# A change to a kernel

A Trainium2 kernel in Tile. Each change is traced through the code before it is run; then its result is given, and at the end why.

## The inputs

From the reference program:

~~~python
kernel_name = 'mk_seq_postln_d1_jaxref_r4_43dfb8'
~~~

The reference program's inputs, by name, type and shape:

~~~text
L0_attn_x: float32 [8, 1024, 256]
L0_attn_Wq: float32 [256, 1024]
L0_attn_bq: float32 [1024]
L0_attn_Wk: float32 [256, 1024]
L0_attn_bk: float32 [1024]
L0_attn_Wv: float32 [256, 1024]
L0_attn_bv: float32 [1024]
L0_attn_Wo: float32 [1024, 256]
L0_attn_bo: float32 [256]
L0_ffn_in_proj_w: float32 [768, 256]
L0_ffn_in_proj_b: float32 [768]
L0_ffn_out_proj_w: float32 [256, 256]
L0_ffn_out_proj_b: float32 [256]
L0_ffn_ln1_g: float32 [256]
L0_ffn_ln1_b: float32 [256]
L0_ffn_ln2_g: float32 [256]
L0_ffn_ln2_b: float32 [256]
L0_ffn_wg: float32 [256, 8]
L0_ffn_w1: float32 [8, 256, 1024]
L0_ffn_b1: float32 [8, 1024]
L0_ffn_w2: float32 [8, 1024, 256]
L0_ffn_b2: float32 [8, 256]
~~~

## The kernel

This version passes the check below. Parts that the changes do not touch are left out, as marked.

~~~python
from contextlib import ExitStack
import concourse.bass as bass
import concourse.tile as tile
from concourse import mybir
from concourse.masks import make_identity, make_upper_triangular
from concourse._compat import with_exitstack
FP = mybir.dt.float32
BF = mybir.dt.bfloat16
I32 = mybir.dt.int32
ET = mybir.EngineType
AF = mybir.ActivationFunctionType
ALU = mybir.AluOpType
AX = mybir.AxisListType
PSUM = bass.MemoryType.PSUM
P = 128
D = 256
DC = D // P
H1, C1 = 16, 64
HID = H1 * C1
L, N = 8, 1024
NT = L * N // P
NJ = N // P
# ... lines 23 to 25 left out
PB = P // L
HW2 = 64
RW = 2 * D + 1
EARLY = 2
# ... lines 30 to 32 left out
def fused_kernel(ctx: ExitStack, tc: tile.TileContext, a: dict, out: bass.AP):
    nc = tc.nc
    const = ctx.enter_context(tc.tile_pool(name="const", bufs=1))
    small = ctx.enter_context(tc.tile_pool(name="small", bufs=4))
    ident = const.tile([P, P], FP, name="ident")
    make_identity(nc, ident)
# ... lines 39 to 44 left out
    def norm_scalars(r, rs=None):
# ... lines 46 to 51 left out
        if rs is None:
# ... lines 53 to 55 left out
    both = ctx.enter_context(tc.tile_pool(name="both", bufs=1))
    share = {
        "wk": both.tile([P, DC, HID], FP, name="wk"),
        "wq": both.tile([P, DC, HID], FP, name="wq"),
        "wv": both.tile([P, DC, HID], FP, name="wv"),
        "bias": both.tile([P, 2, HID + 4 * E], FP, name="bias"),
        "V": both.tile([P, 2, H1, 4, 32], FP, name="V0"),
        "R": both.tile([P, 4, 8, C1], FP, name="R0"),
        "bqk": both.tile([P, 4], FP, name="bqk"),
        "in_b_v": both.tile([P, D + E], FP, name="row_in_b_v"),
        "wg": both.tile([P, DC, E], FP, name="wg"),
        "ww": both.tile([P, DC, 3, E], FP, name="ww"),
        "wrow": both.tile([P, 2, E], FP, name="wrow"),
        "mean": both.tile([P, E], FP, name="mean"),
        **{n: both.tile([P, DC], FP, name=f"col_{n}") for n in ("ln1_g", "ln1_b", "out_b")},
        "rep": both.tile([P, L, PB], BF, name="rep"),
        "other": both.tile([P, L, PB], BF, name="other"),
    }
    view = {
        "wi": share["wk"][:, :, : 3 * D + E],
        "x": [
            share["wq"].rearrange("p c (l d) -> p (c l) d", d=D),
            share["R"].rearrange("p c h i -> p (c h i)").rearrange("p (l d) -> p l d", d=D),
        ],
        "xT": share["wv"].rearrange("p c (b l n) -> p c b l n", l=L, n=PB),
        "qk": share["V"].rearrange("p j h u c -> p (j h u c)").rearrange("p (c w n) -> p c w n", c=DC, w=2),
# ... lines 82 to 85 left out
    V = matrix(share["V"], "j h u c")
    view["experts"] = [
        [matrix(share["wk"], "c f"), matrix(share["wq"], "c f")],
        [matrix(share["wv"], "c f"), matrix(share["bias"], "k f")[:, :FC, :]],
        [V[:, :FC, :], V[:, FC:, :]],
    ]
    phase_a(tc, a, ident, x1_d, norm_scalars, share, view)
# ... lines 93 to 102 left out
    phase_b(tc, a, ident, x1_d, rows_d, lg_d, keep, norm_scalars, share, view)
    phase_c(tc, a, ident, rows_d, keep, out, view)
# ... lines 105 to 123 left out
    nc.gpsimd.memset(new("quarter", [P, 1]), 0.25 * EPS)
def phase_a(tc, a, ident, x1_d, norm_scalars, share, view):
    nc = tc.nc
    G = 4
    NR = 4
    T0, TC = 352, 320
    own = slice(T0, T0 + TC)
    nb = TC // 32
    levels = {
# ... lines 133 to 139 stand in the diff
    whole = {0: both_heads, 1: last_heads, 2: tuple((h, 1, 32, True) for h in range(4))}
    plan = {
        0: whole,
        1: {0: both_heads, 2: ((0, 1, 32, True), (2, 0, 32, False), (3, 0, 32, False))},
        2: {
            1: ((2, 0, 32, False), (3, 0, 64, True)),
            2: ((0, 0, 32, False), (1, 0, 32, False), (2, 1, 32, True), (3, 1, 32, True)),
        },
        3: whole,
# ... lines 149 to 151 left out
    slot = {c: s for s, c in enumerate(chunk)}
    with (
        tc.tile_pool(name="aw", bufs=1) as wp,
        tc.tile_pool(name="ax", bufs=2) as xp,
        tc.tile_pool(name="aone", bufs=1) as op,
        tc.tile_pool(name="atok", bufs=2) as tp,
        tc.tile_pool(name="apair", bufs=3, space=PSUM) as pq,
        tc.tile_pool(name="aps", bufs=1, space=PSUM) as pps,
        tc.manual_schedule(),
    ):
# ... lines 162 to 180 left out
        for to, of, n in ((0, 0, 2), (2, 5, 3), (5, 2, 3)):
            nc.scalar.dma_start(bv[:, to : to + n], bv_c[:, of : of + n], allow_slow_non_contiguous=True)
# ... lines 183 to 193 left out
        )
        for u in range(4):
            r = slice(32 * u, 32 * u + 32)
            nc.vector.tensor_copy(sel[r], ident[r, None, r].to_broadcast([32, 4, 32]))
            nc.vector.tensor_copy(late[r], tri[r, r])
        HH = HID // 2
        lim = {}
        for n, big in (("hi", 3e38), ("lo", -3e38)):
            lim[n] = wp.tile([P, HH], BF, name=f"lim_{n}")
# ... lines 203 to 209 stand in the diff
        )
        nc.vector.tensor_scalar(minus, minus, odd, -1.0, ALU.mult, ALU.mult)
        NV = 2 * H1 - TC // C1
        Rs, Ls, Vs = [], [], []
        for i in range(2):
            Ls.append(wp.tile([P, 16, 4, 32], FP, name=f"L{i}"))
            R = wp.tile([P, 4, 8, C1], FP, name=f"R{i}") if i else share["R"]
            nc.gpsimd.memset(R, 0.0)
            Rs.append(R)
            V = wp.tile([P, NV, 4, 32], FP, name=f"V{i}") if i else share["V"].rearrange("p j h u c -> p (j h) u c")[:, :NV]
            nc.gpsimd.memset(V, 0.0)
            for aa in range(4):
                nc.gpsimd.memset(V[32 * aa : 32 * aa + 32, :, :, 8 * aa + 4 : 8 * aa + 5], 1.0)
            Vs.append(V)
        def preset(i):
            nc.vector.tensor_copy(Ls[i], minus[:, None, :, None].to_broadcast([P, 16, 4, 32]))
        preset(0)
        event = wp.tile([1, 1], FP, name="event")
        wait = mybir.DependencyInfo(mybir.DependencyClass.Sync, mybir.DependencyReason.DATA)
        nd = wp.tile([P, 2, HID], FP, name="nd")
        Ss = [wp.tile([P, 4, 2 * G, C1], FP, name=f"S{i}") for i in range(2)]
        nc.gpsimd.memset(Ss[0][:, :, 2 * G - 2 :, 0:32], 0.0)
        nc.gpsimd.memset(Ss[1][:, :, :3, 0:32], 0.0)
        part = {w: wp.tile([P, 2, TC // 2], FP, name=f"part{w}") for w in (16, 8, 4, 2, 1)}
# ... lines 234 to 239 stand in the diff
            k = state["k", t]
            cols = slice(half * 512, half * 512 + 512)
            ps = pps.tile([P, 512], FP, name="ps")
            for c in range(DC):
                nc.tensor.matmul(ps, xT_of[t][:, c, :], w["k"][:, c, cols], start=c == 0, stop=c == DC - 1)
            nc.vector.tensor_tensor(k[:, cols], ps, bias["k"][:, cols], ALU.add)
        def proj_v(t, half):
            if half == 0:
                state["vT", t] = op.tile([P, HID // P, P], FP, name="vT")
            vT = state["vT", t]
            ps = pps.tile([P, 512], FP, name="ps")
            for i in range(4):
                ch = 4 * half + i
# ... lines 253 to 260 left out
            nc.vector.tensor_tensor(
                vT[:, 4 * half : 4 * half + 4, :],
                ps.rearrange("p (i t) -> p i t", i=4),
                bv[:, 4 * half : 4 * half + 4, None].to_broadcast([P, 4, P]),
                ALU.add,
            )
        def spread_v(t, ww, half):
            src = state["vT", t].rearrange("p i (w u a b) -> p i w u a b", w=2, u=4, a=4)
            for qd in (2 * half, 2 * half + 1):
# ... lines 270 to 278 stand in the diff
            cols = slice(half * 512, half * 512 + 512)
            ps = pps.tile([P, 512], FP, name="ps")
            for c in range(DC):
                nc.tensor.matmul(ps, xT_of[t][:, c, :], w["q"][:, c, cols], start=c == 0, stop=c == DC - 1)
            nc.vector.scalar_tensor_tensor(
                qm[:, 0, cols], ps, C1**-0.5, bias["q"][:, cols], ALU.mult, ALU.add
            )
        def extrema(t, half):
            if half == 0:
                state["qm", t] = xp.tile([P, 2, HID], FP, name="qm")
            k = state["k", t]
            cols = slice(half * HH, half * HH + HH)
# ... lines 291 to 324 stand in the diff
        def gather(r):
            one = nc.gpsimd.memset(event, 0.0)
            for _, dma in state["moved"]:
                tc.add_manual_dep(one.ins, dma.ins.name, wait, reason="operands")
            state["ready", r % 2] = one, state["moved"]
        def scores(t, c, which):
            r = c // 2
            R, Lt = Rs[r % 2], Ls[r % 2]
            h0 = (c % 2) * G
            pair = [pq.tile([P, 2, 512], FP, name="pair") for _ in range(2)]
            bank = [pair[u // 2][:, u % 2, :] for u in range(4)]
            work = plan[c % 4][which]
            n = max(w[2] for w in work)
            starts, at = {}, 0
            for h, jb, m, mask in work:
                starts[h] = at
                at += 4 * m
            fill = [starts[w[0]] for w in work if w[3]]
            masked = [w[0] for w in work if w[3]]
            a0, a1 = fill[0], fill[-1] + 4 * n
            for h, jb, m, mask in sorted(work, key=lambda w: w[3]):
                if h == masked[0]:
                    for u in range(4):
                        pr = slice(32 * u, 32 * u + 32)
                        nc.tensor.matmul(
                            bank[u][:, a0:a1].rearrange("p (n i) -> p n i", i=n)[:, :, 0:32],
                            sel[pr].rearrange("p a j -> p (a j)"),
                            late[pr, None, :].to_broadcast([32, (a1 - a0) // n, 32]),
# ... lines 353 to 356 left out
                for u in range(4):
                    pr = slice(32 * u, 32 * u + 32)
                    one = nc.tensor.matmul(
                        bank[u][:, starts[h] : starts[h] + 4 * m].rearrange("p (b i) -> p b i", i=m),
                        Lt[pr, 2 * (h0 + h) + jb].rearrange("p a j -> p (a j)"),
                        R[pr, :, h0 + h, 64 - m :],
# ... lines 363 to 366 left out
                    ready, moved = state["ready", r % 2]
                    tc.add_manual_dep(one.ins, ready.ins.name, wait, reason="operands")
                    for part_, dma in moved:
                        if part_ is None or part_ == u:
                            tc.declare_no_dep(one.ins, dma.ins, reason="waited for by the event")
            es = spare.pop(0)
            for i in range(2):
                nc.scalar.activation(es[i][:, :, :at], pair[i][:, :, :at], AF.Exp)
            state["e", t, c, which] = es, starts
        def sums(t, c, which):
            ww, g = divmod(c, 4)
# ... lines 378 to 383 left out
            for h in heads:
# ... lines 385 to 389 left out
                spans.append((at, width))
                at += 4 * width
                for x, (k, (_, jb, n, _)) in enumerate(todo):
                    e, starts = state["e", t, c, k]
                    for u in range(4):
                        nc.tensor.matmul(
                            dst[32 * u : 32 * u + 32, :, width - n :],
                            Vs[ww][:, H1 * jb + v, u, :],
# ... lines 398 to 402 left out
            last = alone or which == 1 and g not in inner
            if not alone:
                spare.append(state.pop(("e", t, c, which))[0])
            if last:
                spare.append(state.pop(("e", t, c, 2))[0])
# ... lines 408 to 411 left out
            to = G * (g % 2) + heads[0]
            pieces = [(0, 2)] if spans[0][1] == spans[1][1] else [(0, 1), (1, 1)]
            for x, nh in pieces:
                start, width = spans[x]
                nc.scalar.copy(
                    S[:, :, to + x : to + x + nh, C1 - width :].rearrange("p b h i -> p h b i"),
# ... lines 418 to 421 left out
            if last and g % 2 == 1:
                state["back"] = ww, g
                if c != 1:
                    bring_back(t)
        def bring_back(t):
            ww, g = state["back"]
            S, h0 = Ss[g // 2], g * G
            tok = nd[64 * ww : 64 * ww + 64].rearrange("(x b) s f -> x b s f", b=4)
            Sx = S.rearrange("(x b) c h i -> x b c (h i)", b=8)
            cols = slice((h0 - G) * C1, (h0 + G) * C1)
            for b in range(4):
                nc.gpsimd.dma_start(tok[:, b, 0, cols], Sx[:, b, b, :])
            nc.gpsimd.dma_start(nd[64 * ww : 64 * ww + 64, 1, cols], Sx[:, 4])
        def token_v(t, ps):
            for i in range(2):
                nc.tensor.transpose(ps[:, (2 + i) * P : (3 + i) * P], state["vT", t][:, HID // P - 2 + i, :], ident)
            state["vt", t] = op.tile([P, TC], FP, name="vt")
            state["pv", t] = ps
        def token_v_more(t, ps, at):
            for x, (ch, r) in enumerate(((2, slice(96, 128)), (5, slice(0, 32)))):
                nc.tensor.matmul(
                    ps[:, at + 32 * x : at + 32 * x + 32],
                    state["vT", t][:, slot[ch], :],
                    ident[:, r],
# ... lines 446 to 448 left out
        def token_v_more_out(t, ps, at):
            for x in range(2):
                nc.scalar.copy(
                    state["vt", t][:, (TC - 32) * x : (TC - 32) * x + 32], ps[:, at + 32 * x : at + 32 * x + 32]
                )
        def token_v_out(t):
            nc.scalar.copy(state["vt", t][:, 32 : TC - 32], state["pv", t][:, 2 * P :])
        def token_row(row, level, second):
            w, b, nb = level
            if w:
                return row.rearrange("p (b z i) -> p b z i", z=2, i=w)[:, b : b + nb, second, :]
            return row
        def token_tiles(t, n):
            tiles = []
            flat, at = None, 0
            for w, b, nb in levels[n]:
                if w > 1:
                    if flat is None:
                        size = sum(x * x * y for x, _, y in levels[n] if x > 1)
                        flat = (tp if n != "F" else op).tile([P, size], FP, name="s" if n != "F" else "s4")
                    s = flat[:, at : at + nb * w * w].rearrange("p (b i j) -> p b i j", b=nb, i=w)
                    at += nb * w * w
                else:
                    s = part[w][:, 1, :]
                    s = s[:, :, None] if w else s
                tiles.append(s)
            state["s", t, n] = flat, tiles
        def token_scores(t, n):
            token_tiles(t, n)
            for level, s in zip(levels[n], state["s", t, n][1]):
                w = level[0]
                k, q = token_row(state["k", t][:, own], level, 0), token_row(state["qm", t][:, 0, own], level, 1)
# ... lines 481 to 487 stand in the diff
                m = token_row(state["qm", t][:, 1, own], level, 1)
# ... lines 489 to 512 stand in the diff
        def token_sums(t, n):
            for level, s in zip(levels[n], state["s", t, n][1]):
# ... lines 515 to 537 stand in the diff
            state["attT", t] = op.tile([P, HID // P, P], FP, name="attT")
            ps = pq.tile([P, 2, 512], FP, name="pair").rearrange("p a (c t) -> p (a c) t", t=P)
            for c in range(HID // P):
                nc.tensor.transpose(ps[:, c, :], state["att", t][:, c * P : (c + 1) * P], ident)
            nc.scalar.copy(state["attT", t], ps)
        def residual(t):
            xr = op.tile([P, D], FP, name="xr")
            nc.sync.dma_start(xr, x_d[:, t, :])
            state["xr", t] = xr
        def residual_bias(t):
# ... lines 548 to 550 left out
            ps = pps.tile([P, 512], FP, name="ps")
# ... lines 552 to 561 left out
        def output(t, half):
            attT, ps = state["attT", t], state["po", t]
            for c in range(4 * half, 4 * half + 4):
# ... lines 565 to 567 left out
            if half == 1:
# ... lines 569 to 571 left out
        def normal(t):
# ... lines 573 to 590 left out
        def lead_mask():
# ... lines 592 to 594 left out
            for h in range(2):
                r = slice(h * HW2, h * HW2 + PB)
                nc.vector.tensor_copy(rep[r], ident[r, None, r].to_broadcast([PB, L, PB]))
# ... lines 598 to 600 left out
        def lead_logits():
            def column(n):
                return share[n][:, :, None].to_broadcast([P, DC, E])
            ww, wg, mean, wrow = (share[n] for n in ("ww", "wg", "mean", "wrow"))
            ones = share["wk"][:, 0, HID - P :]
            nc.vector.memset(ones, 1.0)
            w = ww[:, :, 0, :]
# ... lines 608 to 612 left out
            nc.vector.tensor_tensor(w, w, mean[:, None, :].to_broadcast([P, DC, E]), ALU.subtract)
            nc.vector.tensor_copy(view["wi"][:, :, 3 * D :], w)
            nc.vector.tensor_tensor(ww[:, :, 1, :], w, column("out_b"), ALU.mult)
            nc.vector.tensor_tensor(ww[:, :, 2, :], wg, column("ln1_b"), ALU.mult)
            for c in range(DC):
                nc.tensor.matmul(
                    ps[:, 1, : 2 * E],
                    ones,
                    ww[:, c, 1:, :].rearrange("p k e -> p (k e)"),
# ... lines 622 to 626 left out
        def lead_turn(k):
            ps = pq.tile([P, 2, 512], FP, name="pair")
            for i in range(4):
                for c in range(DC):
                    n = 2 * (i % 2) + c
                    nc.tensor.transpose(
                        ps[:, i // 2, n * P : (n + 1) * P], view["x"][0][:, 4 * k + i, c * P : (c + 1) * P], ident
# ... lines 634 to 639 left out
        def lead_qk(c, which):
# ... lines 641 to 643 left out
            for half in range(2):
                for d in range(DC):
                    nc.tensor.matmul(
                        ps[:, half, :],
                        view["wi"][:, d, ch * P : (ch + 1) * P],
                        xT[:, d, half * 512 : half * 512 + 512],
# ... lines 650 to 659 left out
        def lead_v(k):
# ... lines 661 to 671 left out
            nc.vector.tensor_tensor(
                view["v"][:, 2 * k : 2 * k + 2, :],
                ps[:, :, : D + E],
                share["in_b_v"][:, None, :].to_broadcast([P, 2, D + E]),
# ... lines 676 to 686 left out
                (lead_v, 0),
                (lead_v, 1),
                (lead_qk, 1, 0),
                (lead_qk, 1, 1),
                (lead_v, 2),
                (lead_v, 3),
            ],
        }
        between = {
# ... lines 696 to 727 stand in the diff
                return
            which, fn, *args = job
            tt = t + {"+": 1, "": 0, "-": -1, "--": -2, "all": 0}[which]
            if 0 <= tt < NT or which == "all":
                fn(tt, *args)
        proj_k(0, 0)
        extrema(0, 0)
        proj_q(0, 0)
        products(0, 0)
        maxima(0, 0)
# ... lines 738 to 742 left out
        proj_v(0, 1)
        spread_v(0, 0, 0)
        spread_v(0, 0, 1)
        token_v(0, pps.tile([P, 512], FP, name="ps"))
        token_v_more(0, state["pv", 0], 0)
        token_v_more_out(0, state["pv", 0], 0)
        token_v_out(0)
        preset(1)
        extrema(0, 1)
# ... lines 752 to 757 stand in the diff
            live, more = t < NT, t + 1 < NT
# ... lines 759 to 766 stand in the diff
                    gather((c + 1) // 2 % 4)
                if live and c % 2 == 0 and c < 6:
                    build(t, c // 2 + 1)
                elif c == 6 and more:
                    build(t + 1, 0)
                if before is not None:
                    sums(*before)
                    before = None
                if c == 6 and t + 2 < NT:
# ... lines 776 to 778 left out
                for job in fill_a.get(c, ()):
                    side(t, job)
                for fn, *args in lead.get((t, c), ()):
# ... lines 782 to 784 left out
                for job in middle.get(c, ()):
                    side(t, job)
                side(t, between.get(c))
# ... lines 788 to 794 left out
                for job in fill_b.get(c, ()):
                    side(t, job)
        normal(NT - 1)
# ... lines 798 to 800 left out
def phase_b(tc, a, ident, x1_d, rows_d, lg_d, keep, norm_scalars, share, view):
    nc = tc.nc
    HW = 64
    B = P // L
    NB = P // B
    with (
        tc.tile_pool(name="bw", bufs=1) as wp,
        tc.tile_pool(name="bgroup", bufs=2) as gp,
        tc.tile_pool(name="bx", bufs=1) as xp,
        tc.tile_pool(name="bwork", bufs=2) as kp,
        tc.tile_pool(name="bsc", bufs=2, space=PSUM) as p2,
        tc.tile_pool(name="bps", bufs=1, space=PSUM) as p1,
        tc.tile_pool(name="bfill", bufs=3, space=PSUM) as pf,
        tc.manual_schedule(),
    ):
        wi, bqk, rep, other = view["wi"], share["bqk"], share["rep"], share["other"]
        ww, wrow = share["ww"], share["wrow"]
        rows = {"in_b_v": share["in_b_v"]}
        for n in ("out_b", "ln1_g", "ln1_b", "ln2_b"):
            rows[n] = wp.tile([P, D + E], FP, name=f"row_{n}")
            nc.scalar.dma_start(rows[n][:, :D], a[n].partition_broadcast(P))
# ... lines 822 to 830 left out
        G = {("x", 0): view["x"][0], ("x", 1): view["x"][1], ("qk", 0): view["qk"], ("v", 0): view["v"]}
# ... lines 832 to 835 left out
        def beside():
            ps = pf.tile([P, 512], FP, name="fill")
            for k in range(DC):
                for c in range(DC):
                    nc.tensor.matmul(
                        ps[:, k * E : (k + 1) * E],
                        outw[:, c, k * P : (k + 1) * P],
                        ww[:, c, 0, :],
# ... lines 844 to 850 left out
        def turn_x(j, l0):
# ... lines 852 to 855 left out
            for l in range(2):
                for c in range(DC):
                    n = 2 * l + c
                    nc.tensor.transpose(
                        ps[:, n * P : (n + 1) * P], G["x", j][:, l0 + l, c * P : (c + 1) * P], ident
                    )
            for l, copy in enumerate((nc.vector.tensor_copy, nc.scalar.copy)):
                copy(
                    G["xT", j][:, :, :, l0 + l, :],
                    ps[:, l * D : (l + 1) * D].rearrange("p (c b n) -> p c b n", c=DC, n=B),
                )
        def project_qk(j, c, which, half):
            xT = G["xT", j].rearrange("p c b l n -> p c (b l n)")
            cols = slice(half * 512, half * 512 + 512)
            ch = which * DC + c
            ps = pf.tile([P, 512], FP, name="fill")
            for d in range(DC):
                nc.tensor.matmul(
                    ps, wi[:, d, ch * P : (ch + 1) * P], xT[:, d, cols], start=d == 0, stop=d == DC - 1
                )
            nc.scalar.activation(
                G["qk", j][:, c, which, cols],
# ... lines 878 to 882 left out
        def project_v(j, b):
# ... lines 884 to 891 left out
            nc.vector.tensor_tensor(G["v", j][:, b, :], ps[:, : D + E], rows["in_b_v"], ALU.add)
            if b == NB - 1:
                move_logits(j)
        def move_logits(j):
            for l in range(L):
                nc.sync.dma_start(
                    lg_d[j].rearrange("(b n) l e -> l n b e", n=B)[l],
                    G["v", j][l * B : (l + 1) * B, :, D:],
# ... lines 900 to 902 left out
        def scores(j, c, ib):
# ... lines 904 to 906 left out
            for h in range(2):
                nc.tensor.matmul(
                    sc[:, h, :].rearrange("p (b k) -> p b k", b=4),
                    rep[prs[h]].rearrange("p l n -> p (l n)"),
                    other[prs[h]].rearrange("p l n -> p (l n)")[:, None, :].to_broadcast([HW, 4, P]),
# ... lines 912 to 915 left out
            for b in range(4):
                cols = slice((4 * ib + b) * P, (4 * ib + b + 1) * P)
                for h in range(2):
                    nc.tensor.matmul(
                        sc[:, h, b * P : (b + 1) * P],
                        qk[prs[h], c, 0, cols],
                        qk[prs[h], c, 1, cols],
# ... lines 923 to 927 left out
            nc.vector.tensor_reduce(mx, sc.rearrange("p h (b k) -> p (h b) k", b=4), AX.X, ALU.max)
# ... lines 929 to 932 left out
        def weights(state, half):
            sc, mx, s, sm = state
            for g in range(4 * half, 4 * half + 4):
                nc.scalar.activation(
                    s[:, g, :],
                    sc[:, g // 4, (g % 4) * P : (g % 4 + 1) * P],
                    AF.Exp,
# ... lines 940 to 942 left out
        def normed(state):
            sc, mx, s, sm = state
            nc.vector.reciprocal(sm, sm)
            nc.vector.tensor_tensor(s, s, sm[:, :, None].to_broadcast([P, 8, P]), ALU.mult)
        def turn_s(state):
            pt, s = state[0], state[2]
            for g in range(8):
                nc.tensor.transpose(pt[:, g // 4, (g % 4) * P : (g % 4 + 1) * P], s[:, g, :], ident)
# ... lines 951 to 953 left out
        def weighted(j, c, ib, sT):
# ... lines 955 to 968 left out
            nc.scalar.copy(
                G["oT", j][:, c, :, 64 * ib : 64 * ib + 64].rearrange("p l (b n) -> p b l n", n=B),
                ps.rearrange("p (b l n) -> p b l n", b=4, n=B),
            )
        def residual(j, l0):
            xb = kp.tile([P, 2, D], FP, name="xb")
            nc.gpsimd.tensor_tensor(
                xb, G["x", j][:, l0 : l0 + 2, :], rows["out_b"][:, None, :D].to_broadcast([P, 2, D]), ALU.add
            )
            G["xb", j, l0] = xb
        def output(j, l):
# ... lines 980 to 993 left out
            scalars.append(norm_scalars(r, G["rs", j][:, l : l + 1]))
        def normal(j, l0):
# ... lines 996 to 998 left out
            for l in range(2):
                mean, rs = sc[l]
                nc.vector.scalar_tensor_tensor(
                    y[:, l, :], r[:, l, :], mean, rows["ln1_g"][:, :D], ALU.subtract, ALU.mult
                )
                nc.vector.scalar_tensor_tensor(
                    y[:, l, :], y[:, l, :], rs, rows["ln1_b"][:, :D], ALU.mult, ALU.add
                )
            nc.gpsimd.tensor_tensor(
                yx[:, :, D:],
                G["x", j][:, l0 : l0 + 2, :],
                rows["ln2_b"][:, None, :D].to_broadcast([P, 2, D]),
# ... lines 1011 to 1013 left out
        def over_experts(v):
            return v[:, :, None].to_broadcast([P, L, E])
        def exps(j):
            lg = G["lg", j]
            nc.vector.tensor_tensor(lg, lg, over_experts(G["rs", j]), ALU.mult)
            nc.vector.tensor_tensor(lg, lg, wrow[:, None, 1, :].to_broadcast([P, L, E]), ALU.add)
            top = kp.tile([P, L], FP, name="top")
            nc.vector.tensor_reduce(top, lg, AX.X, ALU.max)
            nc.vector.tensor_tensor(lg, lg, over_experts(top), ALU.subtract)
            nc.scalar.activation(lg, lg, AF.Exp)
        def choice(j):
            lg = G["lg", j]
            total = kp.tile([P, L], FP, name="total")
            nc.vector.tensor_reduce(total, lg, AX.X, ALU.add)
            nc.vector.reciprocal(total, total)
            nc.vector.tensor_tensor(lg, lg, over_experts(total), ALU.mult)
            gate = kp.tile([P, L, 1], FP, name="gate")
            nc.vector.tensor_reduce(gate[:, :, 0], lg, AX.X, ALU.max)
            nc.sync.dma_start(rows_v[j][:, :, 2 * D :], gate, allow_slow_non_contiguous=True)
            rank = keep["rank"][:, None, :].to_broadcast([P, L, E])
            nc.vector.tensor_tensor(lg, lg, over_experts(gate[:, :, 0]), ALU.is_equal)
            nc.vector.tensor_tensor(lg, lg, rank, ALU.mult)
            nc.vector.tensor_reduce(red_v[:, j], lg, AX.X, ALU.max)
            nc.vector.tensor_tensor(hot_v[:, j], rank, over_experts(red_v[:, j]), ALU.is_equal)
        def load_expert(e, piece, w1=True):
            f0 = piece * 2 * P
            G["we", e, piece] = []
            for n in ("w1", "w2") if w1 else ("w2",):
                w = kp.tile([P, 2, D], FP, name=n)
                src = a["w1T" if n == "w1" else n][e, f0 : f0 + 2 * P, :]
                nc.sync.dma_start(w, src.rearrange("(c p) d -> p c d", p=P))
                G["we", e, piece].append(w)
# ... lines 1046 to 1073 left out
        def fills(j):
# ... lines 1075 to 1078 left out
            X = 0 <= j < E - EARLY
            def put(part, ok, fn, *args):
                if ok:
                    o[part].append((fn, *args))
            last = j == NJ
# ... lines 1084 to 1093 left out
            put(0, X, expert_bias, EARLY + j, 0)
            put(0, N, project_qk, nxt, 0, 0, 0)
            put(0, O, normal, prv, 0)
# ... lines 1097 to 1102 left out
            put(1, O, normal, prv, 2)
            put(1, O, output, prv, 4)
            put(1, X, expert_bias, EARLY + j, 1)
# ... lines 1106 to 1110 left out
            put(2, O, normal, prv, 4)
# ... lines 1112 to 1114 left out
            put(2, X, expert_bias, EARLY + j, 2)
# ... lines 1116 to 1118 left out
            put(2, O and not last, normal, prv, 6)
# ... lines 1120 to 1123 left out
            put(3, X, expert_bias, EARLY + j, 3)
            put(3, N, project_qk, nxt, 1, 1, 0)
            put(3, O, choice, prv)
            put(3, last, normal, prv, 6)
# ... lines 1128 to 1134 left out
        before = None
        for j in range(NJ + 1):
            parts = fills(j)
            for n in range(4):
                work = list(parts[n])
                def some(k):
                    for _ in range(k):
                        if work and not (n == 0 and before and work[0][0] is output):
                            fn, *args = work.pop(0)
                            fn(*args)
                live = 0 <= j < NJ
                e = {(NJ - 1, 1): EARLY, (NJ - 1, 2): EARLY + 2, (NJ, 0): EARLY + 1}.get((j, n))
                if e is not None:
                    for w, name in zip(view["experts"][e % 3], ("w1T", "w2")):
# ... lines 1149 to 1174 left out
def phase_c(tc, a, ident, rows_d, keep, out, view):
    nc = tc.nc
    ST = CAP // P
    Q = 4
    NQ = NT // Q
    with (
        tc.tile_pool(name="cone", bufs=1) as op,
        tc.tile_pool(name="cwork", bufs=4) as kp,
        tc.tile_pool(name="crow", bufs=6) as gp,
        tc.tile_pool(name="cnorm", bufs=3) as np_,
        tc.tile_pool(name="cp", bufs=3, space=PSUM) as pp,
        tc.tile_pool(name="cw", bufs=1, space=PSUM) as pw,
        tc.tile_pool(name="cq", bufs=4, space=PSUM) as pq,
        tc.manual_schedule(),
    ):
        hot, red, first, place = keep["hot"], keep["red"], keep["first"], keep["place"]
        flat = hot.rearrange("p e t -> p (e t)")
# ... lines 1192 to 1196 left out
        wait = mybir.DependencyInfo(mybir.DependencyClass.Sync, mybir.DependencyReason.DATA)
        def load(e, halves=(0, 1), behind=None):
            if 0 in halves:
                ex[e] = view["experts"][e % 3]
            for h in halves:
                fs = slice(h * FC // 2, (h + 1) * FC // 2)
                for w, n in zip(ex[e], ("w1T", "w2")):
                    one = nc.sync.dma_start(w[:, fs, :], a[n][e].rearrange("(c p) d -> p c d", p=P)[:, fs, :])
                    if behind is not None:
                        tc.add_manual_dep(one.ins, behind.ins.name, wait, reason="transfers in turn with the rows")
# ... lines 1207 to 1234 left out
        p_in = pp.tile([P, 512], FP, name="ps")
        nc.tensor.matmul(p_in, keep["before"], flat, start=True, stop=True)
        p_tot = pp.tile([P, 512], FP, name="ps")
        nc.tensor.matmul(p_tot, keep["ones"], flat, start=True, stop=True)
        slot = new("slot")
# ... lines 1240 to 1251 left out
        p_over = pp.tile([P, 512], FP, name="ps")
        nc.tensor.matmul(p_over[:, :NT], keep["before"], over, start=True, stop=True)
# ... lines 1254 to 1300 left out
        K, KD = 8, 2
        p_tok = pq.tile([P, 512], FP, name="pr")
        column = keep["column"]
        for k in range(NT // K):
# ... lines 1305 to 1319 left out
            both = np_.tile([P, K, 2, NT], BF, name="both")
# ... lines 1321 to 1359 left out
        def turned(q, pair):
            g = st["g", q]
            pt = pp.tile([P, 512], FP, name="ps")
            for i in range(2):
                for c in range(DC):
                    n = 2 * i + c
                    last = nc.tensor.transpose(
# ... lines 1367 to 1395 left out
        def spread(q, k, i, row):
            turn = q + 1 + k
            if turn not in moments:
                moments[turn] = kp.tile([P, 2, Q, 2], FP, name="mv"), set()
# ... lines 1400 to 1441 left out
        def normed(k, q):
            src, dst = st["zn"[k], q], np_.tile([P, Q, D], FP, name="no"[k])
# ... lines 1444 to 1455 left out
        def scatter(q, i):
# ... lines 1457 to 1459 left out
            one = nc.gpsimd.indirect_dma_start(
# ... lines 1461 to 1505 left out
    at = {n[len("L0_attn_") :]: x for n, x in v.items() if n.startswith("L0_attn_")}
# ... lines 1507 to 1530 left out
    aps = {
        n[len("in_") :]: nc.dram_tensor(n, w.shape, mybir.dt.from_np(w.dtype), kind="ExternalInput").ap()
        for n, w in arrays.items()
    }
# ... lines 1535 to 1539 left out
~~~

## The check

Each version is built for the chip and then run in the instruction-level simulator with its race detector on. The run must end, and the outputs must be finite and agree with the reference within bounds. A version can fail by a data race, a semaphore race, a deadlock, NaN or inf, wrong values, a read of memory that it has not written, or a refusal by the build. The simulator fills memory that was never written with NaN and refuses most reads of bytes that still belong to an earlier tile. Tile gives a tile its slot at its first write; tiles of one tag take their slots in the order in which the code first writes them, while other ready work may be reordered; a deadlock over slots is found when the kernel is built.

## Change 1, to the kernel above

~~~diff
--- before.py
+++ after.py
@@ -133,7 +133,8 @@
         "A": [(16, 0, nb // 2)],
         "B": [(16, nb // 2, nb // 2)],
         "C": [(8, 0, 2 * nb)],
-        "F": [(4, 0, 4 * nb), (2, 0, 8 * nb), (1, 0, 16 * nb), (0, 0, TC)],
+        "F": [(4, 0, 4 * nb), (2, 0, 8 * nb)],
+        "D": [(1, 0, 16 * nb), (0, 0, TC)],
     }
     both_heads = ((0, 0, 64, True), (1, 0, 64, True))
     last_heads = ((2, 0, 64, True), (3, 0, 64, True))
@@ -203,7 +204,7 @@
             nc.vector.memset(lim[n], big)
             nc.vector.memset(lim[n].rearrange("p (h c) -> p h c", c=C1)[:, :, 0:1], -big)
         odd = wp.tile([P, 1], FP, name="odd")
-        nc.vector.tensor_reduce(odd, ident.rearrange("p (t s) -> p s t", s=2)[:, 1, :], AX.X, ALU.add)
+        nc.vector.tensor_reduce(odd, ident.rearrange("p (t s b) -> p s t b", s=2, b=4)[:, 1], AX.XY, ALU.add)
         minus = wp.tile([P, 4], FP, name="minus")
         nc.vector.tensor_reduce(
             minus, ident.rearrange("p (u a e) -> p a u e", u=4, a=4), AX.XY, ALU.add
@@ -234,6 +235,10 @@
         corner = share["V"].rearrange("p j h u c -> p (j h u c)")[:, NV * P :].rearrange("p (s f) -> p s f", s=2)
         part[0] = corner
         state = {}
+        def shared(one):
+            state["last"] = one
+        def behind(one):
+            tc.add_manual_dep(one.ins, state["last"].ins.name, wait, reason="shared port")
         def proj_k(t, half):
             if half == 0:
                 state["k", t] = xp.tile([P, HID], FP, name="k")
@@ -270,9 +275,11 @@
                 r, at, n = qd // 2, H1 * (qd % 2), 8 - qd % 2 * (2 + qd // 2)
                 V = Vs[ww][:, at + r : at + r + 2 * n - 1 : 2].rearrange("p i u (a b) -> p i u a b", a=4)
                 for aa in range(4):
-                    nc.vector.tensor_copy(
-                        V[32 * aa : 32 * aa + 32, :, :, aa, 0:4],
-                        src[32 * qd : 32 * qd + 32, :n, ww, :, aa, :],
+                    shared(
+                        nc.vector.tensor_copy(
+                            V[32 * aa : 32 * aa + 32, :, :, aa, 0:4],
+                            src[32 * qd : 32 * qd + 32, :n, ww, :, aa, :],
+                        )
                     )
         def proj_q(t, half):
             qm = state["qm", t]
@@ -291,34 +298,33 @@
             hi = state["qm", t][:, 1, cols]
             nc.vector.tensor_tensor_scan(hi, lim["hi"], k[:, cols], 0.0, ALU.min, ALU.max)
             lo = op.tile([P, HH], FP, name="lo")
-            state["scan", t, half] = nc.vector.tensor_tensor_scan(lo, lim["lo"], k[:, cols], 0.0, ALU.max, ALU.min)
+            shared(nc.vector.tensor_tensor_scan(lo, lim["lo"], k[:, cols], 0.0, ALU.max, ALU.min))
             state["lo", t, half] = lo
         def products(t, half):
             qm = state["qm", t]
             cols = slice(half * HH, half * HH + HH)
             hi, lo = qm[:, 1, cols], state["lo", t, half]
-            nc.gpsimd.tensor_tensor(hi, hi, qm[:, 0, cols], ALU.mult)
+            behind(nc.gpsimd.tensor_tensor(hi, hi, qm[:, 0, cols], ALU.mult))
             nc.gpsimd.tensor_tensor(lo, lo, qm[:, 0, cols], ALU.mult)
         def maxima(t, half):
             hi, lo = state["qm", t][:, 1, half * HH : half * HH + HH], state["lo", t, half]
-            nc.vector.tensor_tensor(hi, hi, lo, ALU.max)
+            shared(nc.vector.tensor_tensor(hi, hi, lo, ALU.max))
         def build(t, r):
             ww, g = divmod(r, 2)
             cols = slice(g * 512, g * 512 + 512)
             tok = slice(64 * ww, 64 * ww + 64)
-            R = Rs[r % 2].rearrange("(x b s) c h i -> x b s c (h i)", b=4, s=2)
+            R = Rs[r % 2].rearrange("(y b) c h i -> y b c (h i)", b=4)
             q = state["qm", t][tok].rearrange("(x b) s f -> x b s f", b=4)
             moved = []
             for b in range(4):
-                for s in range(2):
-                    moved.append((None, nc.gpsimd.dma_start(R[:, b, s, b, :], q[:, b, s, cols])))
-            Lt = Ls[r % 2].rearrange("(u a b s) g c j -> u a b s g c j", u=4, a=4, b=4)
+                moved.append((None, nc.gpsimd.dma_start(R[:, b, b, :], q[:, b, :, cols])))
+            Lt = Ls[r % 2].rearrange("(u a s b) g c j -> u a s b g c j", u=4, a=4, s=2)
             k = state["k", t][tok].rearrange("(u a b) (g j) -> u a b g j", u=4, a=4, j=32)
             for u in range(4):
                 for aa in range(4):
-                    queue = nc.scalar if t + r == 0 and aa % 2 else nc.sync
+                    queue = nc.scalar if t + r == 0 and aa % 2 else nc.gpsimd if u == 3 and aa > 1 else nc.sync
                     one = queue.dma_start(
-                        Lt[u, aa, :, 0, :, aa, :], k[u, aa, :, 16 * g : 16 * g + 16, :]
+                        Lt[u, aa, 0, :, :, aa, :], k[u, aa, :, 16 * g : 16 * g + 16, :]
                     )
                     moved.append((u, one))
             state["moved"] = moved
@@ -481,7 +487,7 @@
                 if w > 1:
                     shape = [P, level[2], w, w]
                     k, q = k[:, :, None, :].to_broadcast(shape), q[:, :, :, None].to_broadcast(shape)
-                nc.vector.tensor_tensor(s, k, q, ALU.mult)
+                shared(nc.vector.tensor_tensor(s, k, q, ALU.mult))
         def token_less(t, n):
             for level, s in zip(levels[n], state["s", t, n][1]):
                 w = level[0]
@@ -489,24 +495,29 @@
                 if w > 1:
                     m = m[:, :, :, None].to_broadcast([P, level[2], w, w])
                 one = nc.gpsimd.tensor_tensor(s, s, m, ALU.subtract)
-                if n == "A" and t + 1 < NT:
-                    tc.add_manual_dep(one.ins, state["scan", t + 1, 0].ins.name, wait, reason="behind the scans")
+                if level is levels[n][0]:
+                    behind(one)
         def token_exp(t, n):
             flat, tiles = state["s", t, n]
-            nc.scalar.activation(flat, flat, AF.Exp)
+            if flat is not None:
+                nc.scalar.activation(flat, flat, AF.Exp)
             for level, s in zip(levels[n], tiles):
                 if level[0] < 2:
                     nc.scalar.activation(s, s, AF.Exp)
         def token_weigh(t, n):
-            for level, s in zip(levels[n], state["s", t, n][1]):
+            work = list(zip(levels[n], state["s", t, n][1]))
+            for level, s in work:
+                if level[0] > 1:
+                    nc.vector.tensor_reduce(token_place(level, 1), s, AX.X, ALU.add)
+            for level, s in work:
                 w, b, nb = level
                 v = token_row(state["vt", t], level, 0)
-                if w < 2:
+                if w > 1:
+                    to, v = s, v[:, :, None, :].to_broadcast([P, nb, w, w])
+                else:
                     num = part[w][:, 0, :]
-                    nc.vector.tensor_tensor(num[:, :, None] if w else num, s, v, ALU.mult)
-                    continue
-                nc.vector.tensor_reduce(token_place(level, 1), s, AX.X, ALU.add)
-                nc.vector.tensor_tensor(s, s, v[:, :, None, :].to_broadcast([P, nb, w, w]), ALU.mult)
+                    to = num[:, :, None] if w else num
+                shared(nc.vector.tensor_tensor(to, s, v, ALU.mult))
         def token_place(level, z):
             w, b, nb = level
             return part[w][:, z, :].rearrange("p (b i) -> p b i", i=w)[:, b : b + nb, :]
@@ -515,23 +526,24 @@
                 if level[0] > 1:
                     nc.vector.tensor_reduce(token_place(level, 0), s, AX.X, ALU.add)
         columns = (slice(0, T0), own, slice(T0 + TC, HID))
+        def complete(t):
+            both = nd[:, :, own]
+            nc.vector.tensor_tensor(both, both, corner, ALU.add)
+            for w, p in part.items():
+                if w == 0:
+                    continue
+                rows = both.rearrange("p s (b z i) -> p s b z i", z=2, i=w)[:, :, :, 1, :]
+                shared(
+                    nc.vector.tensor_tensor(rows, rows, p.rearrange("p s (b i) -> p s b i", i=w), ALU.add)
+                )
         def invert(t, n):
             if n == 0:
                 state["att", t] = op.tile([P, HID], FP, name="att")
-            att = state["att", t]
             cols = columns[n]
-            if n == 1:
-                both = nd[:, :, own]
-                nc.vector.tensor_tensor(both, both, corner, ALU.add)
-                for w, p in part.items():
-                    if w == 0:
-                        continue
-                    rows = both.rearrange("p s (b z i) -> p s b z i", z=2, i=w)[:, :, :, 1, :]
-                    nc.vector.tensor_tensor(rows, rows, p.rearrange("p s (b i) -> p s b i", i=w), ALU.add)
-            nc.vector.reciprocal(att[:, cols], nd[:, 1, cols])
+            nc.vector.reciprocal(state["att", t][:, cols], nd[:, 1, cols])
         def divide(t, n):
             att, cols = state["att", t], columns[n]
-            nc.vector.tensor_tensor(att[:, cols], att[:, cols], nd[:, 0, cols], ALU.mult)
+            shared(nc.vector.tensor_tensor(att[:, cols], att[:, cols], nd[:, 0, cols], ALU.mult))
         def store(t):
             nc.sync.dma_start(x1_d[t * P : (t + 1) * P, :], state["x1o", t])
         def turn(t):
@@ -696,32 +708,41 @@
             0: ("+", proj_k, 0), 1: ("+", proj_k, 1), 2: ("+", proj_q, 0), 3: ("+", proj_q, 1),
             4: ("+", proj_v, 0), 5: ("+", proj_v, 1), 6: ("all", output_v), 7: ("all", output_o),
         }
-        head = {
-            1: [("", token_less, "A"), ("", token_less, "B")],
-        }
         fill_a = {
             0: [("", spread_v, 1, 0), ("", spread_v, 1, 1)],
-            1: [("-", invert, 2), ("-", token_sums, "F")],
             2: [("-", residual)],
-            3: [("", bring_back), ("+", products, 0)],
-            5: [("", token_less, "C"), ("+", products, 1), ("-", residual_bias)],
-            6: [("--", normal), ("+", maxima, 1)],
+            3: [("", bring_back)],
+            5: [("-", residual_bias)],
+            6: [("", token_sums, "B"), ("+", token_scores, "A")],
         }
         middle = {
-            1: [("", token_exp, "A")],
-            2: [("", token_exp, "B")],
-            4: [("", token_exp, "F")],
+            0: [("", token_exp, "A")],
+            2: [("", token_exp, "F")],
+            3: [("", token_exp, "B")],
+            4: [("", token_exp, "D")],
             6: [("", token_exp, "C")],
         }
         fill_b = {
-            0: [("+", extrema, 0)],
-            1: [("-", invert, 1), ("-", divide, 1)],
-            2: [("", token_scores, "F"), ("", token_less, "F"), ("", token_weigh, "A"), ("", token_weigh, "B")],
-            3: [("", token_sums, "A"), ("", token_sums, "B"), ("", token_scores, "C"), ("-", divide, 2)],
-            4: [("-", turn), ("+", maxima, 0), ("+", extrema, 1), ("", token_weigh, "F")],
-            5: [("+", spread_v, 0, 0), ("+", spread_v, 0, 1)],
-            6: [("", token_weigh, "C")],
-            7: [("", token_sums, "C"), ("+", token_scores, "A"), ("", invert, 0), ("+", token_scores, "B"), ("", divide, 0)],
+            0: [
+                ("", token_less, "F"), ("", token_less, "B"),
+                ("-", invert, 0), ("-", invert, 2), ("+", extrema, 0),
+            ],
+            1: [("-", complete), ("", token_weigh, "A"), ("", token_scores, "D")],
+            2: [
+                ("+", products, 0), ("", token_less, "D"),
+                ("-", invert, 1), ("", token_sums, "A"), ("-", divide, 0), ("-", divide, 1), ("-", divide, 2),
+            ],
+            3: [("", token_scores, "C"), ("+", maxima, 0), ("+", extrema, 1), ("", token_weigh, "F")],
+            4: [
+                ("-", turn), ("+", products, 1), ("", token_less, "C"),
+                ("", token_sums, "F"), ("", token_weigh, "B"),
+            ],
+            5: [
+                ("+", spread_v, 0, 0), ("+", spread_v, 0, 1), ("+", maxima, 1), ("--", normal),
+                ("", token_weigh, "D"),
+            ],
+            6: [("", token_weigh, "C"), ("+", token_less, "A"), ("", token_sums, "C"), ("+", token_scores, "F")],
+            7: [("+", token_scores, "B")],
         }
         def side(t, job):
             if job is None:
@@ -752,6 +773,8 @@
         products(0, 1)
         maxima(0, 1)
         token_scores(0, "A")
+        token_less(0, "A")
+        token_scores(0, "F")
         token_scores(0, "B")
         before = None
         for t in range(NT + 1):
@@ -759,8 +782,6 @@
             for c in range(8):
                 mixed = c % 4 in inner
                 first = inner[c % 4][0] == 0 if mixed else 0
-                for job in head.get(c, ()):
-                    side(t, job)
                 if live:
                     scores(t, c, 2)
                 if c % 2 == 1 and (live and c < 7 or more):
~~~

### Trace

1. The diff, hunk by hunk.
   - `levels`: "F" keeps widths 4 and 2; a new "D" holds widths 1 and 0.
   - `odd` is reduced over a (t, s, b) split.
   - `shared`/`behind` record a Vector instruction and make a Pool instruction wait for it.
   - `spread_v`, the second scan, `maxima`, the scores, weigh products, `complete` and `divide` are recorded. The first product and the first `token_less` of a group wait.
   - `build`: partition layout of R and L changes, four R DMAs instead of eight, two L DMAs move to Pool.
   - `token_exp` allows `flat` None; `token_weigh` does its reductions first; `complete` is split from `invert`.
   - The job tables move; `head` goes; the prologue adds `token_less(0, "A")` and `token_scores(0, "F")`.

2. Layout: do L, R and `odd` agree? L partition is now 32u + 8a + 4s + b. R uses `(y b)` with b=4, so partition 4y + b, and y = 2x + s gives 8x + 4s + b. `odd` sums ident columns with s=1 in (t s b), so it is 1 where (p // 4) % 2 = 1: partitions 4 to 7, 12 to 15, and so on, which are the s=1 rows. `minus` is nonzero in column a of group 8a, independent of the inner order. Thus `preset` leaves -1 on the s=1 rows and zero on the s=0 rows. Row 4 (b=0, s=1) of L holds -1 and R's row 4 holds `qm` slot 1 of token 0. They match.

3. Does the merged R transfer carry the elements in that order? Source `q[:, b, :, cols]` is [16, 2, 512], destination `R[:, b, b, :]` is [32, 512]; both hold 16384 elements. Source order is x, s, f; destination is y = 2x + s, f. First trip x=0: s=0 goes to y=0 (partition b), s=1 to partition 4+b; last trip x=15, s=1 to y=31, partition 124+b. The partition step is in dim 0 on both sides, as the Trainium skill's DMA page requires for SBUF. The shapes differ in rank, though. Whether the builder takes equal counts with these different ranks remains a small build risk.

4. L transfer: `Lt[u, aa, 0, :, :, aa, :]` is [b 4, g 16, j 32] and k's slice is [4, 16, 32]. It writes s=0 rows 8aa to 8aa+3 of group u, leaving the -1 rows untouched. For u=3 and aa 2, 3 the queue is Pool, except at the first build, where aa=3 goes to scalar. `gather` loops over all `state["moved"]`, adding a Sync wait to the event memset for each, so 4 + 16 = 20 transfers are awaited whichever queue they take. `declare_no_dep` drops only those with `part_` None or equal to u, and the event covers them. The condition on `declare_no_dep` is unchanged.

5. Can `behind` close a cycle? `state["last"]` is always an instruction already written. The first `behind` is in `products(0, 0)`, after `extrema(0, 0)` set it, and `wait` is defined earlier. Under `manual_schedule` every such edge points backwards in written order. Pool product at c=2 precedes Vector `maxima` at c=3, which waits in the same direction. The old `state["scan", ...]` lookup is removed with its only reader.

6. Slots of tag "s" (bufs=2), written A(0), B(0), C(0), A(1), B(1). C(0) at c=3 needs A(0), whose `token_sums` is at c=2. A(1) at c=6 fill_a needs B(0), whose sums are the job just before it. B(1) at c=7 needs C(0), finished in c=6 fill_b. Tag "s4" (bufs=1): F(1) at c=6 fill_b follows `token_sums` F(0) at c=4. No tile waits for a later release. In the last trip t=NT-1 the "+" jobs do not run.

7. Token chains.
   - A: scores and less at c=6 of the previous t, exp c=0, weigh c=1, sums c=2.
   - F: scores c=6 previous, less c=0, exp c=2, weigh c=3, sums c=4.
   - B: scores c=7, less c=0, exp c=3, weigh c=4, sums c=6.
   - D: scores c=1, less c=2, exp c=4, weigh c=5.
   - C: c=3, 4, 6, 6, 6, with middle before fill_b.

   `token_less(1, "A")` at c=6 reads slot 1 of `qm` over 352 to 672, across both halves; maxima 0 is at c=3 and maxima 1 at c=5. In the prologue both maxima precede it.

8. `lo` has one slot. `extrema` half 1 at c=3 comes after `maxima` half 0 in the same list. `products` 0 at c=2 fill_b follows `proj_q` 0 in between[2]; `products` 1 at c=4 follows `proj_q` 1 at c=3. `extrema` 0 at c=0 fill_b follows `proj_k` 0 in between[0] and creates `qm` before `proj_q` writes it.

9. Does `part` get overwritten before the earlier token block uses it? `complete(t-1)` is first in c=1 fill_b. Next come `token_weigh` A, writing `part[16][:, 1]`, and `token_scores` D, writing `part[1]` and `corner` slot 1. The others follow at c=2 or later. By c=6 all of block t's numerators and denominators are written, before `complete(t)` in the next trip. For D, s is [P,160,1] against num[:, :, None] at width 1, and [P,320] at width 0. `flat` None is guarded.

10. `nd` and `att`. `invert` 0 at c=0 creates `att` and reads columns 0 to 352; `invert` 2 reads 672 to 1024, after the `sums(*before)` at c=0 that ends chunk 7. Own columns are inverted at c=2, after `complete` at c=1. The divides end in c=2 fill_b, before the deferred `bring_back` at c=3 fill_a overwrites columns 0 to 512. `turn` at c=4 then reads a finished `att`. At t=NT these "-" jobs run for NT-1, and `complete` stands where the old additions did, so a lead job into `share["V"]` sees `corner` freed at the same place.

11. `vt` (one slot) has its last reader in `token_weigh` C at c=6 fill_b, where it was before; D at c=5 and B at c=4 are earlier. `normal` for t-2 moves from c=6 to c=5, after its output in the previous trip. Its body is left out.

12. Weighing: no printed access lacks an earlier writer or an order. The riskiest new access is the R transfer into the reordered partitions, closed by y = 2x + s together with `odd` taking bit 2 of the partition and by `gather` waiting for every transfer. What remains is the unequal rank of that DMA and the left-out bodies. The forecast is that the version runs clean and agrees with the reference.

Verdict before the run: it passes the check (chance of passing: 84 in 100).

### Result

The version passed the check. It also gave the right result on a Trainium2 chip.

## Why change 1 passed

A near version deadlocked:

~~~text
DeadlockException: Deadlock detected!
Tile lo_692 (needed by I-693, InstTensorScalarPtr from kernel.py::300) is waiting for a slot of tag 'lo' (without tag= or offset=, a tile's tag is its name) of pool 'aone' (bufs=1); all of that tag's slots are held by lo_418.
Tile ps_892 (needed by I-893, InstMatmult from kernel.py::258) is waiting for a slot of tag 'ps' (without tag= or offset=, a tile's tag is its name) of pool 'aps' (bufs=1); all of that tag's slots are held by ps_785.
If the tiles on a line above must be live at the same time, raise bufs= for their tag or give some of them another tag.
  line 1548, in kernel: with tile.TileContext(nc) as tc:
~~~

From that version to this one (the hunks that bear on the fault; 2 others are left out):

~~~diff
--- before.py
+++ after.py
@@ -717,20 +719,27 @@
             0: [("", token_exp, "A")],
             2: [("", token_exp, "F")],
-            4: [("", token_exp, "B")],
+            3: [("", token_exp, "B")],
+            4: [("", token_exp, "D")],
             6: [("", token_exp, "C")],
         }
         fill_b = {
-            0: [("", token_less, "F"), ("-", invert, 0), ("-", invert, 2), ("+", extrema, 0)],
-            1: [("-", complete), ("", token_weigh, "A")],
+            0: [
+                ("", token_less, "F"), ("", token_less, "B"),
+                ("-", invert, 0), ("-", invert, 2), ("+", extrema, 0),
+            ],
+            1: [("-", complete), ("", token_weigh, "A"), ("", token_scores, "D")],
             2: [
-                ("+", products, 0), ("", token_less, "B"),
+                ("+", products, 0), ("", token_less, "D"),
                 ("-", invert, 1), ("", token_sums, "A"), ("-", divide, 0), ("-", divide, 1), ("-", divide, 2),
             ],
-            3: [("", token_scores, "C"), ("+", extrema, 1), ("", token_weigh, "F")],
+            3: [("", token_scores, "C"), ("+", maxima, 0), ("+", extrema, 1), ("", token_weigh, "F")],
             4: [
                 ("-", turn), ("+", products, 1), ("", token_less, "C"),
-                ("", token_sums, "F"), ("", token_weigh, "B"), ("+", maxima, 0),
+                ("", token_sums, "F"), ("", token_weigh, "B"),
             ],
-            5: [("+", spread_v, 0, 0), ("+", spread_v, 0, 1), ("+", maxima, 1), ("--", normal)],
+            5: [
+                ("+", spread_v, 0, 0), ("+", spread_v, 0, 1), ("+", maxima, 1), ("--", normal),
+                ("", token_weigh, "D"),
+            ],
             6: [("", token_weigh, "C"), ("+", token_less, "A"), ("", token_sums, "C"), ("+", token_scores, "F")],
             7: [("+", token_scores, "B")],
~~~

The tightest place is tag `lo` of pool `aone`, with `bufs=1`. `extrema(t, 1)` writes a second `lo` with the scan inside `shared(...)`. The first is free only after its last reader, `nc.vector.tensor_tensor(hi, hi, lo, ALU.max)` in `maxima(t, 0)`. The passing table has `("+", maxima, 0), ("+", extrema, 1)` at slot 3, so the reader is written first. The next half-0 tile, at slot 0 of the following trip, likewise comes after `("+", maxima, 1)` at slot 5.

The near version had `("+", extrema, 1)` at slot 3 and `("+", maxima, 0)` at the end of slot 4. Both are Vector instructions written in that order. The scan needed the slot that the later maximum would free. The message shows this: `lo_692` waits while `lo_418` holds the only slot. The `ps` line is likely a consequence, a bank whose Vector reader stands behind the blocked scan.

The rule comes from the message and the code: with one buffer, under `manual_schedule`, the last reader must be written before the next first write on the same in-order queue. Splitting off level "D" and the `flat` guard do not touch `lo`. The near fault is a build-time deadlock, so it yields no program; the passing version also ran correctly on the chip.

The trace in hindsight. The forecast was right. Step 8 decided it: `maxima` half 0 precedes `extrema` half 1 in one list. It did not trace the wrap from half 1 to the next half 0, which `("+", maxima, 1)` at slot 5 closes.

Step 7 is false in "reads slot 1 of `qm` over 352 to 672, across both halves": level "A" takes 5 blocks of 32, columns 352 to 512, only half 0; "B" takes 512 to 672. Step 6 is false in "In the last trip t=NT-1": the loop is `range(NT + 1)`, so the last trip is NT; NT-1 is the last live one.

The pass settles step 3's doubt about the unequal ranks. Steps 10 and 11 lean partly on left-out lines.

To carry over. When jobs move between slots of a hand-ordered schedule, check for each `bufs=1` tag that the last reader of the old tile is still written before the first write of the next, including across the trip boundary.
